# A change to a kernel

A Trainium2 kernel in Tile. Each change is traced through the code before it is run; then its result is given, and at the end why.

## The kernel

This version passes the check below.

~~~python
from contextlib import ExitStack
import concourse.bass as bass
import concourse.tile as tile
from concourse import mybir
from concourse.masks import make_identity
from concourse._compat import with_exitstack
F32 = mybir.dt.float32
AF = mybir.ActivationFunctionType
ALU = mybir.AluOpType
AX = mybir.AxisListType
PSUM = bass.MemoryType.PSUM
EPS = 1e-5
HEADS = 16
DH = 64
BIG = 3.0e38
@with_exitstack
def kernel_body(
    ctx: ExitStack,
    tc: tile.TileContext,
    x: bass.AP,
    lat_ctx: bass.AP,
    g_xattn: bass.AP,
    g_ffn: bass.AP,
    ln_m_g: bass.AP,
    ln_m_b: bass.AP,
    ln_l_g: bass.AP,
    ln_l_b: bass.AP,
    wq: bass.AP,
    wkv: bass.AP,
    wout: bass.AP,
    gate_w: bass.AP,
    w1: bass.AP,
    b1: bass.AP,
    w2: bass.AP,
    b2: bass.AP,
    out: bass.AP,
):
    nc = tc.nc
    P = 128
    B, S, D = x.shape
    SC = lat_ctx.shape[1]
    INNER = wq.shape[1]
    E, _, FF = w1.shape
    KD = D // P
    NF = FF // P
    NP = HEADS // 2
    CC = 3
    CP = SC // CC
    NK = SC + S
    T = B * S
    NT = T // P
    TB = 512
    NTB = T // TB
    chunks = [(c * CP, CP) for c in range(CC)] + [(SC, S)]
    NCK = len(chunks)
    xf = x.rearrange("b s d -> (b s) d")
    outf = out.rearrange("b s d -> (b s) d")
    const = ctx.enter_context(tc.tile_pool(name="const", bufs=1))
    xtp = ctx.enter_context(tc.tile_pool(name="xtp", bufs=1))
    wfirst = ctx.enter_context(tc.tile_pool(name="wfirst", bufs=1))
    dram = ctx.enter_context(tc.tile_pool(name="dram", bufs=1, space=bass.MemoryType.DRAM))
    x1d = dram.tile([T, D], F32, name="x1d")
    xT = xtp.tile([P, KD, T], F32, name="xT")
    ident = const.tile([P, P], F32, name="ident")
    make_identity(nc, ident)
    nhalf = const.tile([P, 4], F32, name="nhalf")
    nc.gpsimd.memset(nhalf, -0.5)
    rank = const.tile([P, E], F32, name="rank")
    for e in range(E):
        nc.gpsimd.memset(rank[:, e : e + 1], float(E - e))
    tg = const.tile([P, 2], F32, name="tg")
    nc.sync.dma_start(tg[:, 0:1], g_xattn.partition_broadcast(P))
    nc.sync.dma_start(tg[:, 1:2], g_ffn.partition_broadcast(P))
    nc.scalar.activation(tg, tg, AF.Tanh)
    lnrows = const.tile([4 * KD, P], F32, name="lnrows")
    for n, v in enumerate((ln_m_g, ln_m_b, ln_l_g, ln_l_b)):
        nc.sync.dma_start(lnrows[n * KD : (n + 1) * KD, :], v.rearrange("(k p) -> k p", p=P))
    b1rows = const.tile([E * NF, P], F32, name="b1rows")
    b2_sb = const.tile([E, D], F32, name="b2_sb")
    gw_sb = const.tile([P, KD, E], F32, name="gw_sb")
    lnT = const.tile([P, 4 * KD], F32, name="lnT")
    b1T = const.tile([P, E * NF], F32, name="b1T")
    w1_0 = wfirst.tile([P, KD, FF], F32, name="w1_0")
    w2_0 = wfirst.tile([P, NF, D], F32, name="w2_0")
    def load_expert(e, w1t, w2t):
        nc.sync.dma_start(w1t, w1[e].rearrange("(k p) f -> p k f", p=P))
        nc.sync.dma_start(w2t, w2[e].rearrange("(c p) d -> p c d", p=P))
    def rsqrt_of(pool, mv, n, rows, tag):
        ve = pool.tile([P, n], F32, tag=f"ve{tag}", name=f"ve{tag}")
        nc.vector.tensor_scalar(ve[:rows], mv[:rows, :, 1], EPS, None, ALU.add)
        rs = pool.tile([P, n], F32, tag=f"rs{tag}", name=f"rs{tag}")
        nc.gpsimd.tensor_tensor(rs[:rows], ve[:rows], nhalf[:rows, :n], ALU.pow)
        return rs
    def normalise(pool, dst, src, n, rows, tag):
        st = pool.tile([P, n, 6], F32, tag=f"st{tag}", name=f"st{tag}")
        mv = pool.tile([P, n, 2], F32, tag=f"mv{tag}", name=f"mv{tag}")
        for c in range(n):
            nc.vector.bn_stats(st[:rows, c, :], src[:rows, c, :])
            nc.vector.bn_aggr(mv[:rows, c, :], st[:rows, c, :])
        rs = rsqrt_of(pool, mv, n, rows, tag)
        for c in range(n):
            nc.vector.tensor_scalar(
                dst[:rows, c, :],
                src[:rows, c, :],
                mv[:rows, c, 0:1],
                rs[:rows, c : c + 1],
                ALU.subtract,
                ALU.mult,
            )
    with ExitStack() as at:
        wp = at.enter_context(tc.tile_pool(name="wattn", bufs=1))
        io = at.enter_context(tc.tile_pool(name="io", bufs=3))
        small = at.enter_context(tc.tile_pool(name="small", bufs=3))
        proj = at.enter_context(tc.tile_pool(name="proj", bufs=2))
        soft = at.enter_context(tc.tile_pool(name="soft", bufs=2))
        ps_m = at.enter_context(tc.tile_pool(name="ps_m", bufs=2, space=PSUM))
        ps_s = at.enter_context(tc.tile_pool(name="ps_s", bufs=2, space=PSUM))
        ps_t = at.enter_context(tc.tile_pool(name="ps_t", bufs=1, space=PSUM))
        wq_sb = wp.tile([P, KD, INNER], F32, name="wq_sb")
        wkv_sb = wp.tile([P, KD, 2 * INNER], F32, name="wkv_sb")
        wo_sb = wp.tile([P, NP, D], F32, name="wo_sb")
        xin, cin = {}, {}
        kvT, qT, kT, vv = {}, {}, {}, {}
        outT, lat = {}, {}
        def load(b):
            xin[b] = io.tile([S, 1, D], F32, tag="xin", name=f"xin_{b}", bufs=6)
            nc.sync.dma_start(xin[b][:, 0, :], x[b])
            cin[b] = io.tile([CP, CC, D], F32, tag="cin", name=f"cin_{b}")
            nc.sync.dma_start(cin[b], lat_ctx[b].rearrange("(p c) d -> p c d", c=CC))
        def ln(b):
            normalise(small, cin[b], cin[b], CC, CP, "c")
            lat[b] = io.tile([S, 1, D], F32, tag="lat", name=f"lat_{b}", bufs=2)
            normalise(small, lat[b], xin[b], 1, S, "x")
            normalise(small, lat[b], lat[b], 1, S, "x")
        def turn(b, k):
            if b % 2 == 0 and k == 0:
                kvT[b // 2] = proj.tile([P, KD, 2, NK], F32, tag="kvT", name=f"kvT_{b}")
            ps = ps_m.tile([P, 512], F32, tag="m", name=f"ps_turn_{b}_{k}")
            for c, (o, n) in enumerate(chunks):
                src = cin[b][:, c, :] if c < CC else lat[b][:, 0, :]
                nc.tensor.transpose(
                    ps[:, o : o + n], src[:, k * P : (k + 1) * P], ident[:n, :n]
                )
            dst = kvT[b // 2][:, k, b % 2, :]
            for lo, hi, v in ((0, SC, 0), (SC, NK, 2)):
                nc.scalar.activation(
                    dst[:, lo:hi],
                    ps[:, lo:hi],
                    AF.Identity,
                    bias=lnT[:, (v + 1) * KD + k : (v + 1) * KD + k + 1],
                    scale=lnT[:, v * KD + k : v * KD + k + 1],
                )
        def q_unit(g, i):
            if i == 0:
                qT[g] = proj.tile([P, NP, 2, S], F32, tag="qT", name=f"qT_{g}")
            ps = ps_m.tile([P, 2, S], F32, tag="m", name=f"ps_q_{g}_{i}")
            for k in range(KD):
                nc.tensor.matmul(
                    ps,
                    lhsT=wq_sb[:, k, i * P : (i + 1) * P],
                    rhs=kvT[g][:, k, :, SC:NK],
                    start=(k == 0),
                    stop=(k == KD - 1),
                )
            nc.scalar.mul(qT[g][:, i], ps, DH**-0.5)
        def k_unit(b, i):
            ps = ps_m.tile([P, 512], F32, tag="m", name=f"ps_k_{b}_{i}")
            for k in range(KD):
                nc.tensor.matmul(
                    ps[:, :NK],
                    lhsT=wkv_sb[:, k, i * P : (i + 1) * P],
                    rhs=kvT[b // 2][:, k, b % 2, :],
                    start=(k == 0),
                    stop=(k == KD - 1),
                )
            kT[b, i] = proj.tile([P, NK], F32, tag="kT", name=f"kT_{b}_{i}", bufs=12)
            nc.scalar.copy(kT[b, i], ps[:, :NK])
        def v_unit(b, h, c):
            if c == 0:
                vv[b, h] = proj.tile([CP, NCK, 512], F32, tag="vv", name=f"vv_{b}_{h}", bufs=3)
            o, n = chunks[c]
            ps = ps_m.tile([P, 512], F32, tag="m", name=f"ps_v_{b}_{h}_{c}")
            for k in range(KD):
                nc.tensor.matmul(
                    ps[:n],
                    lhsT=kvT[b // 2][:, k, b % 2, o : o + n],
                    rhs=wkv_sb[:, k, INNER + h * 512 : INNER + (h + 1) * 512],
                    start=(k == 0),
                    stop=(k == KD - 1),
                )
            if c % 2 == 0:
                nc.vector.tensor_copy(vv[b, h][:n, c, :], ps[:n])
            else:
                nc.scalar.copy(vv[b, h][:n, c, :], ps[:n])
        def scores(b, i):
            ps = ps_s.tile([S, 2, 512], F32, tag="s", name=f"ps_s_{b}_{i}")
            for j in range(2):
                r = slice(j * DH, (j + 1) * DH)
                nc.tensor.matmul(
                    ps[:, j, :NK],
                    lhsT=qT[b // 2][r, i, b % 2, :],
                    rhs=kT[b, i][r, :],
                    start=True,
                    stop=True,
                )
            nmx = soft.tile([S, 2], F32, tag="nmx", name=f"nmx_{b}_{i}")
            nc.vector.tensor_reduce(nmx, ps[:, :, :NK], AX.X, ALU.max, negate=True)
            ex = soft.tile([S, 2, NK], F32, tag="ex", name=f"ex_{b}_{i}")
            sm = soft.tile([S, 2], F32, tag="sm", name=f"sm_{b}_{i}")
            for j in range(2):
                nc.scalar.activation(
                    ex[:, j, :],
                    ps[:, j, :NK],
                    AF.Exp,
                    bias=nmx[:, j : j + 1],
                    accum_out=sm[:, j : j + 1],
                )
            rc = soft.tile([S, 2], F32, tag="rc", name=f"rc_{b}_{i}")
            nc.vector.reciprocal(rc, sm)
            for j in range(2):
                nc.vector.tensor_scalar_mul(ex[:, j, :], ex[:, j, :], rc[:, j : j + 1])
            return ex
        def turn_attn(b, i, ex):
            ps = ps_t.tile([P, 2, 512], F32, tag="t", name=f"ps_t_{b}_{i}")
            for j in range(2):
                for c, (o, n) in enumerate(chunks):
                    nc.tensor.transpose(
                        ps[:n, j, c * S : (c + 1) * S], ex[:, j, o : o + n], ident[:S, :S]
                    )
            exT = soft.tile([P, 2, NCK * S], F32, tag="exT", name=f"exT_{b}_{i}")
            nc.vector.tensor_copy(exT[:CP, :, : CC * S], ps[:CP, :, : CC * S])
            nc.vector.tensor_copy(exT[:S, :, CC * S :], ps[:S, :, CC * S : NCK * S])
            return exT
        def attend(b, i, exT):
            if i == 0:
                outT[b] = soft.tile([P, NP, S], F32, tag="outT", name=f"outT_{b}")
            ps = ps_m.tile([P, S], F32, tag="m", name=f"ps_o_{b}_{i}")
            for c, (_, n) in enumerate(chunks):
                for j in range(2):
                    h = 2 * i + j
                    nc.tensor.matmul(
                        ps[j * DH : (j + 1) * DH, :],
                        lhsT=vv[b, h // 8][:n, c, (h % 8) * DH : (h % 8 + 1) * DH],
                        rhs=exT[:n, j, c * S : (c + 1) * S],
                        start=(c == 0),
                        stop=(c == NCK - 1),
                    )
            nc.scalar.copy(outT[b][:, i, :], ps)
        xn = {}
        def post_a(b):
            ps = ps_m.tile([S, D], F32, tag="m", name=f"ps_p_{b}")
            for i in range(NP):
                nc.tensor.matmul(
                    ps,
                    lhsT=outT[b][:, i, :],
                    rhs=wo_sb[:, i, :],
                    start=(i == 0),
                    stop=(i == NP - 1),
                )
            x1 = io.tile([S, 1, D], F32, tag="x1", name=f"x1_{b}", bufs=2)
            nc.vector.scalar_tensor_tensor(
                x1[:, 0, :], ps, tg[:S, 0:1], xin[b][:, 0, :], ALU.mult, ALU.add
            )
            nc.sync.dma_start(x1d[b * S : (b + 1) * S, :], x1[:, 0, :])
            xn[b] = io.tile([S, 1, D], F32, tag="xn", name=f"xn_{b}", bufs=2)
            normalise(small, xn[b], x1, 1, S, "x")
        def post_b(b):
            ps = ps_m.tile([P, KD, S], F32, tag="m", name=f"ps_xn_{b}")
            for k in range(KD):
                nc.tensor.transpose(
                    ps[:, k, :], xn[b][:, 0, k * P : (k + 1) * P], ident[:S, :S]
                )
            nc.vector.tensor_copy(xT[:, :, b * S : (b + 1) * S], ps)
        def projections(b):
            units = [lambda i=i: k_unit(b, i) for i in range(NP)]
            units += [lambda h=h, c=c: v_unit(b, h, c) for h in range(2) for c in range(NCK)]
            return units
        load(0)
        nc.sync.dma_start(wq_sb, wq.rearrange("(k p) f -> p k f", p=P))
        load(1)
        nc.sync.dma_start(wkv_sb, wkv.rearrange("(k p) f -> p k f", p=P))
        load(2)
        nc.sync.dma_start(wo_sb, wout.rearrange("(c p) d -> p c d", p=P))
        nc.sync.dma_start(b1rows, b1.rearrange("e (c p) -> (e c) p", p=P))
        nc.sync.dma_start(b2_sb, b2)
        nc.sync.dma_start(gw_sb, gate_w.rearrange("(k p) e -> p k e", p=P))
        ps = ps_m.tile([P, 4 * KD], F32, tag="m", name="ps_ln")
        nc.tensor.transpose(ps, lnrows, ident[: 4 * KD, : 4 * KD])
        nc.vector.tensor_copy(lnT, ps)
        for b in range(2):
            ln(b)
            for k in range(KD):
                turn(b, k)
        for i in range(NP):
            q_unit(0, i)
        for unit in projections(0):
            unit()
        ln(2)
        load(3)
        ps = ps_m.tile([P, E * NF], F32, tag="m", name="ps_b1")
        nc.tensor.transpose(ps, b1rows, ident[: E * NF, : E * NF])
        nc.vector.tensor_copy(b1T, ps)
        for k in range(KD):
            turn(2, k)
        ahead = scores(0, 0)
        for b in range(B):
            units = []
            if b + 3 < B:
                units.append(lambda b=b: ln(b + 3))
            if b > 0:
                units.append(lambda b=b: post_a(b - 1))
            if b % 2 == 1 and b + 1 < B:
                units += [lambda i=i, b=b: q_unit((b + 1) // 2, i) for i in range(NP)]
            if b + 1 < B:
                units += projections(b + 1)
            if b > 0:
                units.insert((len(units) + 1) // 2, lambda b=b: post_b(b - 1))
            if b + 3 < B:
                for k in range(KD):
                    units.append(lambda k=k, b=b: turn(b + 3, k))
            if b + 4 < B:
                load(b + 4)
            if b == 2:
                load_expert(0, w1_0, w2_0)
            steps = NP - 1
            for i in range(NP):
                ex = ahead
                if i + 1 < NP:
                    ahead = scores(b, i + 1)
                elif b + 1 < B:
                    ahead = scores(b + 1, 0)
                exT = turn_attn(b, i, ex)
                if i < steps:
                    for unit in units[len(units) * i // steps : len(units) * (i + 1) // steps]:
                        unit()
                attend(b, i, exT)
        post_a(B - 1)
        post_b(B - 1)
    wpool = ctx.enter_context(tc.tile_pool(name="wexp", bufs=2))
    accp = ctx.enter_context(tc.tile_pool(name="accp", bufs=1))
    hpool = ctx.enter_context(tc.tile_pool(name="hpool", bufs=2))
    rp = ctx.enter_context(tc.tile_pool(name="route", bufs=1))
    ps_h = ctx.enter_context(tc.tile_pool(name="ps_h", bufs=3, space=PSUM))
    ps_y = ctx.enter_context(tc.tile_pool(name="ps_y", bufs=3, space=PSUM))
    ps_r = ctx.enter_context(tc.tile_pool(name="ps_r", bufs=2, space=PSUM))
    acc = accp.tile([P, NT, D], F32, name="acc")
    for q in range(0, NT, 4):
        nc.sync.dma_start(
            acc[:, q : q + 4, :],
            x1d[q * P : (q + 4) * P, :].rearrange("(t p) d -> p t d", p=P),
        )
    experts = {0: (w1_0, w2_0)}
    def fetch(e):
        w1t = wpool.tile([P, KD, FF], F32, tag="w1", name=f"w1_{e}")
        w2t = wpool.tile([P, NF, D], F32, tag="w2", name=f"w2_{e}")
        load_expert(e, w1t, w2t)
        experts[e] = (w1t, w2t)
    fetch(1)
    psl = ps_r.tile([P, NT, E], F32, tag="r", name="ps_logits")
    for t in range(NT):
        for k in range(KD):
            nc.tensor.matmul(
                psl[:, t, :],
                lhsT=xT[:, k, t * P : (t + 1) * P],
                rhs=gw_sb[:, k, :],
                start=(k == 0),
                stop=(k == KD - 1),
            )
    lg = rp.tile([P, NT, E], F32, name="lg")
    nc.vector.tensor_copy(lg, psl)
    def over_e(v):
        return v.unsqueeze(2).to_broadcast([P, NT, E])
    def first_largest(src, n):
        mx = rp.tile([P, NT], F32, name=f"mx{n}")
        nc.vector.tensor_reduce(mx, src, AX.X, ALU.max)
        sel = rp.tile([P, NT, E], F32, name=f"sel{n}")
        nc.vector.tensor_tensor(sel, src, over_e(mx), ALU.is_equal)
        nc.vector.tensor_tensor(
            sel, sel, rank.unsqueeze(1).to_broadcast([P, NT, E]), ALU.mult
        )
        top = rp.tile([P, NT], F32, name=f"top{n}")
        nc.vector.tensor_reduce(top, sel, AX.X, ALU.max)
        nc.vector.tensor_tensor(sel, sel, over_e(top), ALU.is_equal)
        return mx, sel
    m1, s1 = first_largest(lg, 1)
    rest = rp.tile([P, NT, E], F32, name="rest")
    nc.vector.scalar_tensor_tensor(rest, s1, -BIG, lg, ALU.mult, ALU.add)
    m2, s2 = first_largest(rest, 2)
    p2 = rp.tile([P, NT], F32, name="p2")
    nc.vector.tensor_tensor(p2, m2, m1, ALU.subtract)
    nc.scalar.activation(p2, p2, AF.Exp)
    den = rp.tile([P, NT], F32, name="den")
    nc.vector.tensor_scalar(den, p2, 1.0, None, ALU.add)
    c1 = rp.tile([P, NT], F32, name="c1")
    nc.vector.reciprocal(c1, den)
    nc.vector.tensor_scalar(c1, c1, tg[:, 1:2], None, ALU.mult)
    c2 = rp.tile([P, NT], F32, name="c2")
    nc.vector.tensor_tensor(c2, c1, p2, ALU.mult)
    gates = rp.tile([P, NT, E], F32, name="gates")
    nc.vector.tensor_tensor(s1, s1, over_e(c1), ALU.mult)
    nc.vector.tensor_tensor(s2, s2, over_e(c2), ALU.mult)
    nc.vector.tensor_tensor(gates, s1, s2, ALU.add)
    gT = rp.tile([E, NT, P], F32, name="gT")
    def add_b2():
        for q in range(0, NT, 4):
            ps = ps_r.tile([E, 4, P], F32, tag="r", name=f"ps_gT_{q}")
            for t in range(4):
                nc.tensor.transpose(ps[:, t, :], gates[:, q + t, :], ident)
            nc.vector.tensor_copy(gT[:, q : q + 4, :], ps)
        for t in range(NT):
            ps = ps_r.tile([P, D], F32, tag="r", name=f"ps_b2_{t}")
            nc.tensor.matmul(ps, lhsT=gT[:, t, :], rhs=b2_sb, start=True, stop=True)
            nc.vector.tensor_tensor(acc[:, t, :], ps, acc[:, t, :], ALU.add)
    def hidden(e, tb):
        w1t, _ = experts[e]
        h = hpool.tile([P, NF, TB], F32, tag="h", name=f"h_{e}_{tb}")
        for f in range(NF):
            ps = ps_h.tile([P, TB], F32, tag="h", name=f"ps_h_{e}_{tb}_{f}")
            for k in range(KD):
                nc.tensor.matmul(
                    ps,
                    lhsT=w1t[:, k, f * P : (f + 1) * P],
                    rhs=xT[:, k, tb * TB : (tb + 1) * TB],
                    start=(k == 0),
                    stop=(k == KD - 1),
                )
            nc.scalar.activation(
                h[:, f, :], ps, AF.Gelu, bias=b1T[:, e * NF + f : e * NF + f + 1]
            )
        return h
    def combine(e, tb, h):
        _, w2t = experts[e]
        for s in range(TB // P):
            t = tb * (TB // P) + s
            ps = ps_y.tile([P, D], F32, tag="y", name=f"ps_y_{e}_{t}")
            for f in range(NF):
                nc.tensor.matmul(
                    ps,
                    lhsT=h[:, f, s * P : (s + 1) * P],
                    rhs=w2t[:, f, :],
                    start=(f == 0),
                    stop=(f == NF - 1),
                )
            nc.vector.scalar_tensor_tensor(
                acc[:, t, :], ps, gates[:, t, e : e + 1], acc[:, t, :], ALU.mult, ALU.add
            )
            if e == E - 1:
                nc.sync.dma_start(outf[t * P : (t + 1) * P, :], acc[:, t, :])
    pending = None
    for e in range(E):
        for tb in range(NTB):
            if tb == 1 and 1 <= e < E - 1:
                fetch(e + 1)
            h = hidden(e, tb)
            if pending is None:
                add_b2()
            else:
                combine(*pending)
            pending = (e, tb, h)
    combine(*pending)
_INS = [
    "x", "ctx_1024", "g_xattn", "g_ffn",
    "L0_xattn_ln_m_g", "L0_xattn_ln_m_b", "L0_xattn_ln_l_g", "L0_xattn_ln_l_b",
    "L0_xattn_Wq", "L0_xattn_Wkv", "L0_xattn_Wout",
    "L0_ffn_gate_w", "L0_ffn_w1", "L0_ffn_b1", "L0_ffn_w2", "L0_ffn_b2",
]
_OUTS = [((32, 112, 256), "float32")]
def kernel(**inputs):
    import numpy as _np
    import concourse.bacc as _bacc
    import concourse.tile as _tile
    from concourse import mybir as _mybir
    from concourse.bass_utils import run_bass_kernel_spmd as _run
    nc = _bacc.Bacc("TRN2", target_bir_lowering=False, num_devices=1)
    arrays, args = {}, []
    for name in _INS:
        a = _np.ascontiguousarray(inputs[name])
        arrays[f"in_{name}_dram"] = a
        args.append(nc.dram_tensor(f"in_{name}_dram", a.shape, _mybir.dt.from_np(a.dtype), kind="ExternalInput").ap())
    for i, (shape, dtype) in enumerate(_OUTS):
        dt = _mybir.dt.from_np(_np.dtype(dtype))
        args.append(nc.dram_tensor(f"out_{i}_dram", shape, dt, kind="ExternalOutput").ap())
    with _tile.TileContext(nc) as tc:
        kernel_body(tc, *args)
    r = _run(nc, [arrays], core_ids=[0])
    got = tuple(r.results[0][f"out_{i}_dram"] for i in range(len(_OUTS)))
    return got[0]
~~~

## The check

Each version is built for the chip and then run in the instruction-level simulator with its race detector on. The run must end, and the outputs must be finite and agree with the reference within bounds. A version can fail by a data race, a semaphore race, a deadlock, NaN or inf, wrong values, a read of memory that it has not written, or a refusal by the build. The simulator fills memory that was never written with NaN and refuses most reads of bytes that still belong to an earlier tile. Tile gives a tile its slot at its first write; tiles of one tag take their slots in the order in which the code first writes them, while other ready work may be reordered; a deadlock over slots is found when the kernel is built.

## Change 1, to the kernel above

~~~diff
--- before.py
+++ after.py
@@ -5,6 +5,7 @@
 from concourse.masks import make_identity
 from concourse._compat import with_exitstack
 F32 = mybir.dt.float32
+I32 = mybir.dt.int32
 AF = mybir.ActivationFunctionType
 ALU = mybir.AluOpType
 AX = mybir.AxisListType
@@ -48,19 +49,19 @@
     CP = SC // CC
     NK = SC + S
     T = B * S
-    NT = T // P
-    TB = 512
-    NTB = T // TB
+    CAP = T
+    PADS = E * CAP
+    NSLOT = 2 * T // P + E - 1
+    C = D + 4
+    RG = 4
     chunks = [(c * CP, CP) for c in range(CC)] + [(SC, S)]
     NCK = len(chunks)
-    xf = x.rearrange("b s d -> (b s) d")
     outf = out.rearrange("b s d -> (b s) d")
     const = ctx.enter_context(tc.tile_pool(name="const", bufs=1))
-    xtp = ctx.enter_context(tc.tile_pool(name="xtp", bufs=1))
-    wfirst = ctx.enter_context(tc.tile_pool(name="wfirst", bufs=1))
     dram = ctx.enter_context(tc.tile_pool(name="dram", bufs=1, space=bass.MemoryType.DRAM))
-    x1d = dram.tile([T, D], F32, name="x1d")
-    xT = xtp.tile([P, KD, T], F32, name="xT")
+    acc = dram.tile([T + P, D], F32, name="acc")
+    xg = dram.tile([E * CAP + P, C], F32, name="xg")
+    b1d = dram.tile([E, P, NF], F32, name="b1d")
     ident = const.tile([P, P], F32, name="ident")
     make_identity(nc, ident)
     nhalf = const.tile([P, 4], F32, name="nhalf")
@@ -68,6 +69,32 @@
     rank = const.tile([P, E], F32, name="rank")
     for e in range(E):
         nc.gpsimd.memset(rank[:, e : e + 1], float(E - e))
+    eoff = const.tile([P, E], F32, name="eoff")
+    for e in range(E):
+        nc.gpsimd.memset(eoff[:, e : e + 1], float(e * CAP))
+    ones = const.tile([P, P], F32, name="ones")
+    nc.gpsimd.memset(ones, 1.0)
+    before = const.tile([P, P], F32, name="before")
+    nc.gpsimd.memset(before, 1.0)
+    nc.gpsimd.affine_select(
+        out=before,
+        in_=before,
+        pattern=[[1, P]],
+        compare_op=ALU.is_gt,
+        fill=0.0,
+        base=0,
+        channel_multiplier=-1,
+    )
+    tok = const.tile([S, B], I32, name="tok")
+    nc.gpsimd.iota(tok, pattern=[[S, B]], base=0, channel_multiplier=1)
+    pad = const.tile([P, C], F32, name="pad")
+    nc.gpsimd.memset(pad, 0.0)
+    nc.gpsimd.iota(
+        pad[:, D + 1 : D + 2].bitcast(I32), pattern=[[0, 1]], base=T, channel_multiplier=1
+    )
+    lg = const.tile([S, B, E], F32, name="lg")
+    macc = const.tile([S, E], F32, name="macc")
+    nc.gpsimd.memset(macc, 0.0)
     tg = const.tile([P, 2], F32, name="tg")
     nc.sync.dma_start(tg[:, 0:1], g_xattn.partition_broadcast(P))
     nc.sync.dma_start(tg[:, 1:2], g_ffn.partition_broadcast(P))
@@ -76,15 +103,13 @@
     for n, v in enumerate((ln_m_g, ln_m_b, ln_l_g, ln_l_b)):
         nc.sync.dma_start(lnrows[n * KD : (n + 1) * KD, :], v.rearrange("(k p) -> k p", p=P))
     b1rows = const.tile([E * NF, P], F32, name="b1rows")
-    b2_sb = const.tile([E, D], F32, name="b2_sb")
     gw_sb = const.tile([P, KD, E], F32, name="gw_sb")
     lnT = const.tile([P, 4 * KD], F32, name="lnT")
     b1T = const.tile([P, E * NF], F32, name="b1T")
-    w1_0 = wfirst.tile([P, KD, FF], F32, name="w1_0")
-    w2_0 = wfirst.tile([P, NF, D], F32, name="w2_0")
-    def load_expert(e, w1t, w2t):
-        nc.sync.dma_start(w1t, w1[e].rearrange("(k p) f -> p k f", p=P))
-        nc.sync.dma_start(w2t, w2[e].rearrange("(c p) d -> p c d", p=P))
+    def fill(n):
+        q = CAP // P
+        rows = xg[n * CAP : (n + 1) * CAP, :].rearrange("(q p) c -> p q c", p=P)
+        nc.scalar.dma_start(rows, pad.unsqueeze(1).to_broadcast([P, q, C]))
     def rsqrt_of(pool, mv, n, rows, tag):
         ve = pool.tile([P, n], F32, tag=f"ve{tag}", name=f"ve{tag}")
         nc.vector.tensor_scalar(ve[:rows], mv[:rows, :, 1], EPS, None, ALU.add)
@@ -112,6 +137,8 @@
         io = at.enter_context(tc.tile_pool(name="io", bufs=3))
         small = at.enter_context(tc.tile_pool(name="small", bufs=3))
         proj = at.enter_context(tc.tile_pool(name="proj", bufs=2))
+        rows = at.enter_context(tc.tile_pool(name="rows", bufs=2))
+        rt = at.enter_context(tc.tile_pool(name="rt", bufs=2))
         soft = at.enter_context(tc.tile_pool(name="soft", bufs=2))
         ps_m = at.enter_context(tc.tile_pool(name="ps_m", bufs=2, space=PSUM))
         ps_s = at.enter_context(tc.tile_pool(name="ps_s", bufs=2, space=PSUM))
@@ -246,8 +273,12 @@
                         stop=(c == NCK - 1),
                     )
             nc.scalar.copy(outT[b][:, i, :], ps)
-        xn = {}
+        xr, sel, topv = {}, {}, {}
         def post_a(b):
+            g, j = divmod(b, RG)
+            if j == 0:
+                xr[g] = rows.tile([S, RG, 2, C], F32, tag="xr", name=f"xr_{g}")
+                nc.gpsimd.memset(xr[g][:, :, :, D + 2 :], 0.0)
             ps = ps_m.tile([S, D], F32, tag="m", name=f"ps_p_{b}")
             for i in range(NP):
                 nc.tensor.matmul(
@@ -261,28 +292,97 @@
             nc.vector.scalar_tensor_tensor(
                 x1[:, 0, :], ps, tg[:S, 0:1], xin[b][:, 0, :], ALU.mult, ALU.add
             )
-            nc.sync.dma_start(x1d[b * S : (b + 1) * S, :], x1[:, 0, :])
-            xn[b] = io.tile([S, 1, D], F32, tag="xn", name=f"xn_{b}", bufs=2)
-            normalise(small, xn[b], x1, 1, S, "x")
+            nc.sync.dma_start(acc[b * S : (b + 1) * S, :], x1[:, 0, :])
+            normalise(small, xr[g][:, j, 0:1, :D], x1, 1, S, "x")
+            nc.gpsimd.tensor_copy(xr[g][:, j, 1, :D], xr[g][:, j, 0, :D])
         def post_b(b):
+            g, j = divmod(b, RG)
             ps = ps_m.tile([P, KD, S], F32, tag="m", name=f"ps_xn_{b}")
             for k in range(KD):
                 nc.tensor.transpose(
-                    ps[:, k, :], xn[b][:, 0, k * P : (k + 1) * P], ident[:S, :S]
-                )
-            nc.vector.tensor_copy(xT[:, :, b * S : (b + 1) * S], ps)
+                    ps[:, k, :], xr[g][:, j, 0, k * P : (k + 1) * P], ident[:S, :S]
+                )
+            xT = io.tile([P, KD, S], F32, tag="xT", name=f"xT_{b}", bufs=2)
+            nc.vector.tensor_copy(xT, ps)
+            ps = ps_m.tile([S, E], F32, tag="m", name=f"ps_lg_{b}")
+            for k in range(KD):
+                nc.tensor.matmul(
+                    ps, lhsT=xT[:, k, :], rhs=gw_sb[:, k, :], start=(k == 0), stop=(k == KD - 1)
+                )
+            nc.vector.tensor_copy(lg[:, b, :], ps)
+        def over_e(v):
+            return v.unsqueeze(2).to_broadcast([S, RG, E])
+        def over_b(v):
+            return v.unsqueeze(1).to_broadcast([S, RG, E])
+        def first_largest(src, n, g):
+            mx = rt.tile([S, RG], F32, tag=f"mx{n}", name=f"mx{n}_{g}")
+            nc.vector.tensor_reduce(mx, src, AX.X, ALU.max)
+            at = rt.tile([S, RG, E], F32, tag=f"sel{n}", name=f"sel{n}_{g}")
+            nc.vector.tensor_tensor(at, src, over_e(mx), ALU.is_equal)
+            nc.vector.tensor_tensor(at, at, over_b(rank[:S]), ALU.mult)
+            top = rt.tile([S, RG], F32, tag=f"top{n}", name=f"top{n}_{g}")
+            nc.vector.tensor_reduce(top, at, AX.X, ALU.max)
+            nc.vector.tensor_tensor(at, at, over_e(top), ALU.is_equal)
+            return mx, at
+        def route(g):
+            logits = lg[:, g * RG : (g + 1) * RG, :]
+            m1, s1 = first_largest(logits, 1, g)
+            rest = rt.tile([S, RG, E], F32, tag="rest", name=f"rest_{g}")
+            nc.vector.scalar_tensor_tensor(rest, s1, -BIG, logits, ALU.mult, ALU.add)
+            m2, s2 = first_largest(rest, 2, g)
+            p2 = rt.tile([S, RG], F32, tag="p2", name=f"p2_{g}")
+            nc.vector.tensor_tensor(p2, m2, m1, ALU.subtract)
+            nc.scalar.activation(p2, p2, AF.Exp)
+            both = rt.tile([S, RG, E], F32, tag="both", name=f"both_{g}")
+            nc.vector.tensor_tensor(both, s1, s2, ALU.add)
+            had = rt.tile([S, RG, E], F32, tag="had", name=f"had_{g}")
+            nc.vector.tensor_copy(had[:, 0, :], macc)
+            for j in range(1, RG):
+                nc.vector.tensor_tensor(
+                    had[:, j, :], had[:, j - 1, :], both[:, j - 1, :], ALU.add
+                )
+            nc.vector.tensor_tensor(macc, had[:, RG - 1, :], both[:, RG - 1, :], ALU.add)
+            ps = ps_m.tile([S, RG, E], F32, tag="m", name=f"ps_pos_{g}")
+            nc.tensor.matmul(ps, lhsT=before[:S, :S], rhs=both, start=True, stop=False)
+            nc.tensor.matmul(ps, lhsT=ones[:S, :S], rhs=had, start=False, stop=True)
+            place = rt.tile([S, RG, E], F32, tag="place", name=f"place_{g}")
+            nc.vector.tensor_tensor(place, ps, over_b(eoff[:S]), ALU.add)
+            slot = rt.tile([S, 2, RG], F32, tag="slot", name=f"slot_{g}")
+            for k, s in enumerate((s1, s2)):
+                nc.vector.tensor_tensor(s, s, place, ALU.mult)
+                nc.vector.tensor_reduce(slot[:, k, :], s, AX.X, ALU.add)
+            sloti = rt.tile([S, 2, RG], I32, tag="sloti", name=f"sloti_{g}")
+            nc.vector.tensor_copy(sloti, slot)
+            den = rt.tile([S, RG], F32, tag="den", name=f"den_{g}")
+            nc.vector.tensor_scalar(den, p2, 1.0, None, ALU.add)
+            c1 = rt.tile([S, RG], F32, tag="c1", name=f"c1_{g}")
+            nc.vector.reciprocal(c1, den)
+            nc.vector.tensor_scalar(xr[g][:, :, 0, D], c1, tg[:S, 1:2], None, ALU.mult)
+            nc.vector.tensor_tensor(xr[g][:, :, 1, D], xr[g][:, :, 0, D], p2, ALU.mult)
+            for k in range(2):
+                nc.gpsimd.tensor_copy(
+                    xr[g][:, :, k, D + 1].bitcast(I32), tok[:, g * RG : (g + 1) * RG]
+                )
+            for j in range(RG):
+                for k in range(2):
+                    nc.gpsimd.indirect_dma_start(
+                        out=xg[:, :],
+                        out_offset=bass.IndirectOffsetOnAxis(ap=sloti[:, k, j : j + 1], axis=0),
+                        in_=xr[g][:, j, k, :],
+                        in_offset=None,
+                    )
         def projections(b):
             units = [lambda i=i: k_unit(b, i) for i in range(NP)]
             units += [lambda h=h, c=c: v_unit(b, h, c) for h in range(2) for c in range(NCK)]
             return units
         load(0)
+        nc.scalar.dma_start(xg[PADS : PADS + P, :], pad)
         nc.sync.dma_start(wq_sb, wq.rearrange("(k p) f -> p k f", p=P))
         load(1)
         nc.sync.dma_start(wkv_sb, wkv.rearrange("(k p) f -> p k f", p=P))
         load(2)
         nc.sync.dma_start(wo_sb, wout.rearrange("(c p) d -> p c d", p=P))
         nc.sync.dma_start(b1rows, b1.rearrange("e (c p) -> (e c) p", p=P))
-        nc.sync.dma_start(b2_sb, b2)
         nc.sync.dma_start(gw_sb, gate_w.rearrange("(k p) e -> p k e", p=P))
         ps = ps_m.tile([P, 4 * KD], F32, tag="m", name="ps_ln")
         nc.tensor.transpose(ps, lnrows, ident[: 4 * KD, : 4 * KD])
@@ -300,6 +400,9 @@
         ps = ps_m.tile([P, E * NF], F32, tag="m", name="ps_b1")
         nc.tensor.transpose(ps, b1rows, ident[: E * NF, : E * NF])
         nc.vector.tensor_copy(b1T, ps)
+        nc.sync.dma_start(
+            b1d.rearrange("e p c -> p e c"), b1T.rearrange("p (e c) -> p e c", e=E)
+        )
         for k in range(KD):
             turn(2, k)
         ahead = scores(0, 0)
@@ -315,13 +418,16 @@
                 units += projections(b + 1)
             if b > 0:
                 units.insert((len(units) + 1) // 2, lambda b=b: post_b(b - 1))
+            if b > 0 and b % RG == 0:
+                units.append(lambda b=b: route(b // RG - 1))
             if b + 3 < B:
                 for k in range(KD):
                     units.append(lambda k=k, b=b: turn(b + 3, k))
             if b + 4 < B:
                 load(b + 4)
-            if b == 2:
-                load_expert(0, w1_0, w2_0)
+            if b < E // 2:
+                fill(2 * b)
+                fill(2 * b + 1)
             steps = NP - 1
             for i in range(NP):
                 ex = ahead
@@ -336,128 +442,138 @@
                 attend(b, i, exT)
         post_a(B - 1)
         post_b(B - 1)
+        route(B // RG - 1)
     wpool = ctx.enter_context(tc.tile_pool(name="wexp", bufs=2))
-    accp = ctx.enter_context(tc.tile_pool(name="accp", bufs=1))
-    hpool = ctx.enter_context(tc.tile_pool(name="hpool", bufs=2))
-    rp = ctx.enter_context(tc.tile_pool(name="route", bufs=1))
-    ps_h = ctx.enter_context(tc.tile_pool(name="ps_h", bufs=3, space=PSUM))
-    ps_y = ctx.enter_context(tc.tile_pool(name="ps_y", bufs=3, space=PSUM))
+    tiles = ctx.enter_context(tc.tile_pool(name="tiles", bufs=2))
+    mp = ctx.enter_context(tc.tile_pool(name="map", bufs=1))
+    ps_h = ctx.enter_context(tc.tile_pool(name="ps_h", bufs=4, space=PSUM))
+    ps_y = ctx.enter_context(tc.tile_pool(name="ps_y", bufs=2, space=PSUM))
     ps_r = ctx.enter_context(tc.tile_pool(name="ps_r", bufs=2, space=PSUM))
-    acc = accp.tile([P, NT, D], F32, name="acc")
-    for q in range(0, NT, 4):
-        nc.sync.dma_start(
-            acc[:, q : q + 4, :],
-            x1d[q * P : (q + 4) * P, :].rearrange("(t p) d -> p t d", p=P),
+    ps = ps_r.tile([P, E], F32, tag="r", name="ps_count")
+    nc.tensor.matmul(ps, lhsT=ones[:S, :], rhs=macc, start=True, stop=True)
+    whole = mp.tile([P, E], I32, name="whole")
+    nc.vector.tensor_scalar(whole, ps, float(P - 1), None, ALU.add)
+    nc.vector.tensor_single_scalar(whole, whole, -P, op=ALU.bitwise_and)
+    size = mp.tile([P, E], F32, name="size")
+    nc.vector.tensor_copy(size, whole)
+    first = mp.tile([P, E + 1], F32, name="first")
+    nc.vector.memset(first[:, 0:1], 0.0)
+    for e in range(E):
+        nc.vector.tensor_tensor(
+            first[:, e + 1 : e + 2], first[:, e : e + 1], size[:, e : e + 1], ALU.add
         )
-    experts = {0: (w1_0, w2_0)}
-    def fetch(e):
-        w1t = wpool.tile([P, KD, FF], F32, tag="w1", name=f"w1_{e}")
-        w2t = wpool.tile([P, NF, D], F32, tag="w2", name=f"w2_{e}")
-        load_expert(e, w1t, w2t)
-        experts[e] = (w1t, w2t)
-    fetch(1)
-    psl = ps_r.tile([P, NT, E], F32, tag="r", name="ps_logits")
-    for t in range(NT):
+    row = mp.tile([P, 1], F32, name="row")
+    nc.gpsimd.iota(
+        row, pattern=[[0, 1]], base=0, channel_multiplier=P, allow_small_or_imprecise_dtypes=True
+    )
+    begun = mp.tile([P, E], F32, name="begun")
+    nc.vector.tensor_scalar(begun, first[:, :E], row, None, ALU.is_le)
+    where = mp.tile([P, 2], F32, name="where")
+    nc.vector.tensor_reduce(where[:, 0:1], begun, AX.X, ALU.add)
+    nc.vector.tensor_scalar(where[:, 0:1], where[:, 0:1], -1.0, None, ALU.add)
+    nc.vector.tensor_tensor(begun, begun, first[:, :E], ALU.mult)
+    base = mp.tile([P, 1], F32, name="base")
+    nc.vector.tensor_reduce(base, begun, AX.X, ALU.max)
+    nc.vector.tensor_tensor(base, row, base, ALU.subtract)
+    nc.vector.scalar_tensor_tensor(
+        where[:, 1:2], where[:, 0:1], float(CAP), base, ALU.mult, ALU.add
+    )
+    used = mp.tile([P, 1], F32, name="used")
+    nc.vector.tensor_tensor(used, row, first[:, E : E + 1], ALU.is_lt)
+    nc.vector.tensor_scalar(where[:, 1:2], where[:, 1:2], float(-PADS), None, ALU.add)
+    nc.vector.tensor_scalar(
+        where[:, 1:2], where[:, 1:2], used, float(PADS), ALU.mult, ALU.add
+    )
+    wherei = mp.tile([P, 2], I32, name="wherei")
+    nc.vector.tensor_copy(wherei, where)
+    got = {}
+    def fetch(t):
+        safe = "both are made above from counts that add up to 2 * T"
+        e = nc.values_load(
+            wherei[t : t + 1, 0:1],
+            engines=[mybir.EngineType.SP],
+            min_val=0,
+            max_val=E - 1,
+            skip_runtime_bounds_check_because=safe,
+        )
+        r = nc.values_load(
+            wherei[t : t + 1, 1:2],
+            engines=[mybir.EngineType.SP],
+            min_val=0,
+            max_val=PADS,
+            skip_runtime_bounds_check_because=safe,
+        )
+        xs = tiles.tile([P, C], F32, tag="xs", name=f"xs_{t}", bufs=4)
+        nc.sync.dma_start(xs, xg[bass.ds(r, P), :])
+        w1t = wpool.tile([P, KD, FF], F32, tag="w1", name=f"w1_{t}")
+        nc.sync.dma_start(w1t, w1[bass.ds(e, 1)].rearrange("o (k p) f -> p (o k) f", p=P))
+        b1t = wpool.tile([P, NF], F32, tag="b1", name=f"b1_{t}", bufs=3)
+        nc.sync.dma_start(b1t, b1d[bass.ds(e, 1)].rearrange("o p c -> p (o c)"))
+        w2t = wpool.tile([P, NF, D], F32, tag="w2", name=f"w2_{t}")
+        nc.sync.dma_start(w2t, w2[bass.ds(e, 1)].rearrange("o (c p) d -> p (o c) d", p=P))
+        b2t = wpool.tile([P, D], F32, tag="b2", name=f"b2_{t}", bufs=3)
+        nc.sync.dma_start(b2t, b2[bass.ds(e, 1), :].to_broadcast([P, D]))
+        got[t] = (xs, w1t, b1t, w2t, b2t)
+    def turn_rows(t):
+        xs = got[t][0]
+        ps = ps_r.tile([P, KD, P], F32, tag="r", name=f"ps_x_{t}")
         for k in range(KD):
-            nc.tensor.matmul(
-                psl[:, t, :],
-                lhsT=xT[:, k, t * P : (t + 1) * P],
-                rhs=gw_sb[:, k, :],
-                start=(k == 0),
-                stop=(k == KD - 1),
-            )
-    lg = rp.tile([P, NT, E], F32, name="lg")
-    nc.vector.tensor_copy(lg, psl)
-    def over_e(v):
-        return v.unsqueeze(2).to_broadcast([P, NT, E])
-    def first_largest(src, n):
-        mx = rp.tile([P, NT], F32, name=f"mx{n}")
-        nc.vector.tensor_reduce(mx, src, AX.X, ALU.max)
-        sel = rp.tile([P, NT, E], F32, name=f"sel{n}")
-        nc.vector.tensor_tensor(sel, src, over_e(mx), ALU.is_equal)
-        nc.vector.tensor_tensor(
-            sel, sel, rank.unsqueeze(1).to_broadcast([P, NT, E]), ALU.mult
-        )
-        top = rp.tile([P, NT], F32, name=f"top{n}")
-        nc.vector.tensor_reduce(top, sel, AX.X, ALU.max)
-        nc.vector.tensor_tensor(sel, sel, over_e(top), ALU.is_equal)
-        return mx, sel
-    m1, s1 = first_largest(lg, 1)
-    rest = rp.tile([P, NT, E], F32, name="rest")
-    nc.vector.scalar_tensor_tensor(rest, s1, -BIG, lg, ALU.mult, ALU.add)
-    m2, s2 = first_largest(rest, 2)
-    p2 = rp.tile([P, NT], F32, name="p2")
-    nc.vector.tensor_tensor(p2, m2, m1, ALU.subtract)
-    nc.scalar.activation(p2, p2, AF.Exp)
-    den = rp.tile([P, NT], F32, name="den")
-    nc.vector.tensor_scalar(den, p2, 1.0, None, ALU.add)
-    c1 = rp.tile([P, NT], F32, name="c1")
-    nc.vector.reciprocal(c1, den)
-    nc.vector.tensor_scalar(c1, c1, tg[:, 1:2], None, ALU.mult)
-    c2 = rp.tile([P, NT], F32, name="c2")
-    nc.vector.tensor_tensor(c2, c1, p2, ALU.mult)
-    gates = rp.tile([P, NT, E], F32, name="gates")
-    nc.vector.tensor_tensor(s1, s1, over_e(c1), ALU.mult)
-    nc.vector.tensor_tensor(s2, s2, over_e(c2), ALU.mult)
-    nc.vector.tensor_tensor(gates, s1, s2, ALU.add)
-    gT = rp.tile([E, NT, P], F32, name="gT")
-    def add_b2():
-        for q in range(0, NT, 4):
-            ps = ps_r.tile([E, 4, P], F32, tag="r", name=f"ps_gT_{q}")
-            for t in range(4):
-                nc.tensor.transpose(ps[:, t, :], gates[:, q + t, :], ident)
-            nc.vector.tensor_copy(gT[:, q : q + 4, :], ps)
-        for t in range(NT):
-            ps = ps_r.tile([P, D], F32, tag="r", name=f"ps_b2_{t}")
-            nc.tensor.matmul(ps, lhsT=gT[:, t, :], rhs=b2_sb, start=True, stop=True)
-            nc.vector.tensor_tensor(acc[:, t, :], ps, acc[:, t, :], ALU.add)
-    def hidden(e, tb):
-        w1t, _ = experts[e]
-        h = hpool.tile([P, NF, TB], F32, tag="h", name=f"h_{e}_{tb}")
+            nc.tensor.transpose(ps[:, k, :], xs[:, k * P : (k + 1) * P], ident)
+        xsT = tiles.tile([P, KD, P], F32, tag="xsT", name=f"xsT_{t}")
+        nc.vector.tensor_copy(xsT, ps)
+        return xsT
+    def hidden(t, xsT):
+        _, w1t, b1t, _, _ = got[t]
+        h = tiles.tile([P, NF, P], F32, tag="h", name=f"h_{t}")
         for f in range(NF):
-            ps = ps_h.tile([P, TB], F32, tag="h", name=f"ps_h_{e}_{tb}_{f}")
+            ps = ps_h.tile([P, P], F32, tag="h", name=f"ps_h_{t}_{f}")
             for k in range(KD):
                 nc.tensor.matmul(
                     ps,
                     lhsT=w1t[:, k, f * P : (f + 1) * P],
-                    rhs=xT[:, k, tb * TB : (tb + 1) * TB],
+                    rhs=xsT[:, k, :],
                     start=(k == 0),
                     stop=(k == KD - 1),
                 )
-            nc.scalar.activation(
-                h[:, f, :], ps, AF.Gelu, bias=b1T[:, e * NF + f : e * NF + f + 1]
+            nc.scalar.activation(h[:, f, :], ps, AF.Gelu, bias=b1t[:, f : f + 1])
+        return h
+    def combine(t, h):
+        xs, _, _, w2t, b2t = got.pop(t)
+        ps = ps_y.tile([P, D], F32, tag="y", name=f"ps_y_{t}")
+        for f in range(NF):
+            nc.tensor.matmul(
+                ps, lhsT=h[:, f, :], rhs=w2t[:, f, :], start=(f == 0), stop=(f == NF - 1)
             )
-        return h
-    def combine(e, tb, h):
-        _, w2t = experts[e]
-        for s in range(TB // P):
-            t = tb * (TB // P) + s
-            ps = ps_y.tile([P, D], F32, tag="y", name=f"ps_y_{e}_{t}")
-            for f in range(NF):
-                nc.tensor.matmul(
-                    ps,
-                    lhsT=h[:, f, s * P : (s + 1) * P],
-                    rhs=w2t[:, f, :],
-                    start=(f == 0),
-                    stop=(f == NF - 1),
-                )
-            nc.vector.scalar_tensor_tensor(
-                acc[:, t, :], ps, gates[:, t, e : e + 1], acc[:, t, :], ALU.mult, ALU.add
-            )
-            if e == E - 1:
-                nc.sync.dma_start(outf[t * P : (t + 1) * P, :], acc[:, t, :])
+        y = tiles.tile([P, D], F32, tag="y", name=f"y_{t}")
+        nc.vector.tensor_tensor(y, ps, b2t, ALU.add)
+        nc.vector.tensor_scalar(y, y, xs[:, D : D + 1], None, ALU.mult)
+        nc.gpsimd.indirect_dma_start(
+            out=acc[:, :],
+            out_offset=bass.IndirectOffsetOnAxis(ap=xs[:, D + 1 : D + 2].bitcast(I32), axis=0),
+            in_=y,
+            in_offset=None,
+            compute_op=ALU.add,
+        )
+    fetch(0)
+    fetch(1)
+    xsT = turn_rows(0)
     pending = None
-    for e in range(E):
-        for tb in range(NTB):
-            if tb == 1 and 1 <= e < E - 1:
-                fetch(e + 1)
-            h = hidden(e, tb)
-            if pending is None:
-                add_b2()
-            else:
-                combine(*pending)
-            pending = (e, tb, h)
+    for t in range(NSLOT):
+        h = hidden(t, xsT)
+        if t + 1 < NSLOT:
+            xsT = turn_rows(t + 1)
+        if pending is not None:
+            combine(*pending)
+        pending = (t, h)
+        if t + 2 < NSLOT:
+            fetch(t + 2)
     combine(*pending)
+    half = T // 2
+    for n, eng in enumerate((nc.sync, nc.scalar)):
+        eng.dma_start(
+            outf[n * half : (n + 1) * half, :].rearrange("(p q) d -> p (q d)", p=P),
+            acc[n * half : (n + 1) * half, :].rearrange("(p q) d -> p (q d)", p=P),
+        )
 _INS = [
     "x", "ctx_1024", "g_xattn", "g_ffn",
     "L0_xattn_ln_m_g", "L0_xattn_ln_m_b", "L0_xattn_ln_l_g", "L0_xattn_ln_l_b",
~~~

### Trace

1. Hunks in order.
- `I32`; new constants `CAP = T`, `PADS`, `NSLOT`, `C = D + 4`, `RG = 4`. DRAM tiles `acc`, `xg`, `b1d` replace `x1d`, `xT`, `wfirst`.
- New const tiles `eoff`, `ones`, `before`, `tok`, `pad`, `lg`, `macc`; `fill(n)` pads `xg` from the ACT queue.
- Pools `rows`, `rt` (bufs 2). `post_a` writes `acc` and `xr`; `post_b` makes logits; `route(g)` scatters `xr` into `xg`.
- Prologue: pad block of `xg`, `b1d` store; loop gains `route` and `fill`.
- Expert phase: slot map `wherei`, `fetch` with dynamic addresses, tags `w1`, `w2` (2), `b1`, `b2` (3), `xs` (4), PSUM 4+2+2, accumulating scatter into `acc`, final copy to `outf`.

2. Sizes. B=32, S=112, D=256, KD=2, T=3584, C=260. E and FF are not printed; `b1rows` forces E*NF <= 128. With E=8, NSLOT = 56+7 = 63. The rounded sizes sum to at most 56 + E - 1 blocks, so NSLOT suffices. `outf` halves: 1792 = 128*14. PSUM in the expert phase is 4+2+2 = 8 banks; `ps_x` is 1 KiB, `ps_h` 512 B. SBUF: `xT` (28,672 B) and `wfirst` leave const; `xr` adds 2*4*2*260*4 = 16,640 B, so the total falls.

3. Are all `xg` rows written before a scatter or read? `if b < E // 2: fill(2b), fill(2b+1)`; with E=8, b=0..3 fill all experts. `route(0)` is a unit of b=4, issued later. For E above 8, `fill` at b=4 still comes before the units, but b=5 and later would overwrite scattered rows; E is not printed, so this stays open. The scatter's `out=xg[:, :]` overlaps every fill, so the write-after-write is visible to Tile. Each fill carries 28 rows × 128 partitions, far under the descriptor limit.

4. Is `xr` complete? Columns `:D` come from `normalise` and the GpSimd copy, `D` from the two vector writes in `route`, `D+1` from `tok`, `D+2:` from the memset at j=0. `route(g)` is appended after `post_b(4g+3)`, which is inserted mid-list; the last runs after `post_b(31)`. `lg[:, 4g:4g+4]` is written by then. `xr[g+1]` is first written at b=4g+5, after `route(g)`; 2 slots are ample.

5. Positions. `before[p, f] = 1` where f - p > 0; as `lhsT` it counts earlier partitions. `had[:, j]` holds per-partition counts of earlier batches, and `ones` sums them. Places are unique per expert and below CAP, since each token picks an expert once. The PSUM group is one bank, start then stop. Values below E*3584 are exact in fp32.

6. Slot map. `whole = ps + 127` to int32, then `& -128`; the immediate -P goes to a bitwise op, and how the builder encodes it is not printed. `begun = first <= row`; with an empty expert, ties pick the last index, which is the non-empty one. r = e*CAP + row - first[e]; 3584 = 28*128, so a block stays inside its expert. Unused slots give r = PADS. `values_load` reads partition t of `wherei`, written on all 128 partitions, t <= 62.

7. Slots in the expert loop: does `fetch` wait on later code? Run by hand, tag `w2`, bufs 2:
- Prologue: `fetch(0)`, `fetch(1)` take both slots: `w2_0`, `w2_1`.
- t=0: `hidden(0)`, `turn_rows(1)`, `pending is None` so no combine, then `fetch(2)`. `w1_2` takes the slot of `w1_0`, whose reader `hidden(0)` is already issued. `w2_2` needs the slot of `w2_0`, whose only reader `combine(0)` is issued at t=1, after this write.
- t=1: `hidden(1)`, `turn_rows(2)`, `combine(0)`, `fetch(3)`.
Does `combine(0)` depend on anything behind `w2_2`? It needs `h_0`, `w2_0`, `b2_0`, `xs_0`, none from `fetch(2)`. `turn_rows(2)` precedes it in code and needs `xs_2`, which is issued before `w2t` inside `fetch`. `b2_2` follows `w2_2` but is read only at `combine(2)`. So even with SP blocked at `w2_2`, PE reaches `combine(0)` and frees the slot. The passing order is a forward wait without a cycle, and other ready work may be reordered. Middle trip t=30: `fetch(32)` waits for `combine(30)` at t=31, preceded by `turn_rows(32)` with `xs_32` already issued. Same shape.
- `b1` (3): `b1_{t+2}` reuses `b1_{t-1}`, long read. `b2` (3): `b2_{t+2}` reuses `b2_{t-1}`, read by `combine(t-1)` just before. `xs` (4): reuses `xs_{t-2}`, whose scatter was issued a trip earlier. `h` (2): `h_t` is written while `h_{t-1}` is live; `h_{t-2}` was consumed. No deadlock follows.

8. The accumulating scatter into `acc`. `acc = dram.tile([T + P, D])`. Writers before the expert phase: `acc[b * S : (b + 1) * S, :]` for b = 0..31, rows 0..3583. Rows 3584..3711 have no writer. Padding rows carry index `T + p` (`base=T, channel_multiplier=1`), so a block's padded rows add into `acc[3584 + p]`. The Trainium skill, DMA: Bandwidth & Descriptors, states that an accumulating DMA reads its destination and then writes it. The scatter therefore reads rows never written. This is reached on practically any input: the expert counts sum to 7168, and either some block is partial or the trailing slots are unused and read the all-pad block at PADS; NSLOT exceeds 56, so at least one padded row is certain. The value added is finite × gate 0 = 0, onto NaN fill. Those rows never reach `outf`, which copies rows below T only. No line of the diff initialises `acc[T:]`.

9. Duplicates and ordering in that scatter. Within one block the tokens are distinct and pad indices `T + p` are distinct by partition, as `fill` puts `pad[p]` at row q*128+p and blocks are 128-aligned. Successive scatters all name `acc[:, :]`, so Tile sees read and write overlap between them and with the final copy. The offset operand `xs[:, D+1]` is a declared input.

10. Integer bits in fp32 tiles: token ids are small denormal patterns, moved only by DMA and int32 copies; the transposes cover columns below 256. `b1d` is written in the prologue after `b1T`. Registers: 126 `values_load` on SP, with short lives, at most a few fetches ahead; the Trainium skill does not say how many fit.

11. Weighing. Slots, positions and `xg` coverage close. The one fault the printed lines show is step 8: a read-modify-write of `acc[3584:3712]`, never written, certain on every schedule at the first padded block. It does not reach the output, so a pass remains possible if the destination read of an accumulate goes unflagged; it could also surface as NaN on the way. Builder refusals (bitwise immediate, registers) are possible but unshown. The forecast is a read of unwritten memory.

Verdict before the run: it reads memory that it has not written, or goes out of bounds (chance of passing: 36 in 100).

### Result

The version passed the check. It also gave the right result on a Trainium2 chip.

## Why change 1 passed

A near version read memory that it had not written, or went out of bounds:

~~~text
RuntimeError: Attempt to read data for sbuf tensor xr_0_916 (id: 175) accessed memory that's partially uninitialized
~~~

From that version to this one:

~~~diff
--- before.py
+++ after.py
@@ -279,4 +279,5 @@
             if j == 0:
                 xr[g] = rows.tile([S, RG, 2, C], F32, tag="xr", name=f"xr_{g}")
+                nc.gpsimd.memset(xr[g][:, :, :, D + 2 :], 0.0)
             ps = ps_m.tile([S, D], F32, tag="m", name=f"ps_p_{b}")
             for i in range(NP):
~~~

The easiest place to break is the scatter in `route`: `in_=xr[g][:, j, k, :]` reads all `C = D + 4` = 260 columns of an SBUF row. Columns 0–255 come from `normalise` and the GpSimd copy, 256 from the two gate writes, and 257 from `tok`. Columns 258 and 259 have one writer, `nc.gpsimd.memset(xr[g][:, :, :, D + 2 :], 0.0)`, run at `j == 0` for all `RG` batches and both copies.

The near version lacks that line, and its message names `xr_0_916` as "partially uninitialized". The reader is not named; it is likely the first scatter of `route(0)`. The rule comes from the message: this read of partly unwritten SBUF is refused, which is stricter than a NaN fill. No compute uses those two columns; the near version on a chip: not run.

The second risk is `acc[T:]`, rows 3584–3711, which have no initial writer. Padded rows add into them through `base=T, channel_multiplier=1`. The code confines them: the final copy reads `acc[n * half : (n + 1) * half, :]`, rows 0–3583 only. The passing version has this read-modify-write, and the check did not flag it. The right result on the chip comes from its own run.

The trace in hindsight. Step 11 went wrong. Step 8's facts stand: "Rows 3584..3711 have no writer", and the Trainium skill, DMA: Bandwidth & Descriptors, does state that an accumulate reads its destination. Step 11 then called this "the one fault the printed lines show", and forecast that this DRAM read is refused, though it allowed that the destination read of an accumulate might go unflagged.

The check as stated fills unwritten memory with NaN, refuses bytes of an earlier tile, and lists a read of memory that the version has not written as a failure; the run shows that it did not count this one. `acc` is allocated once in the `dram` pool, so no earlier tile owned it. Step 8 had already found that those rows "never reach `outf`", and `half = T // 2` confirms it. That left a sink whose contents are harmless and an open question, whether the check counts the destination read of an accumulate; the run answers that here it did not.

Step 4 closed the `xr` risk with the right line. Step 3's "For E above 8" is loose: `fill` at b=5 needs E of 12 or more. Step 2 says that `xT` and `wfirst` "leave const"; they had the pools `xtp` and `wfirst` of their own, which does not change its sum.

To carry over. When a change scatters whole SBUF rows wider than their payload, list a writer for every column, padding included. When an accumulating DMA lands in unwritten F32 DRAM sink rows, as in `acc` here, check whether any later copy reads those rows before counting it as a fault.
